# A change to a kernel

A Trainium2 kernel in raw Bass for eight cores. Each change is traced through the code before it is run; then its result is given, and at the end why.

## The inputs

From the reference program:

~~~python
kernel_name = 'mk_conv_preact_d1_conv_nchw64_92bac9'
_drawn_inputs = setup_inputs
def setup_inputs(seed: int = 0):
    np.random.seed(seed)
    _w = jnp.asarray
    def _rec_inputs():
        import jax
        import jax.numpy as jnp
        _gk = jax.random.key(seed)
        x = -0.000125 + 0.9999 * jax.random.normal(jax.random.fold_in(_gk, 1), (8, 64, 256, 256), jnp.float32)
        return x
    x = _rec_inputs()
    def _L0_conv_setup():
        import jax, jax.numpy as jnp
        import numpy as np
        P = 4
        key = jax.random.key(seed)
        k = jax.random.split(key, 6)
        B, C, H, W, HID = (8, 64, 256, 256, 256)
        return {'x': jax.random.normal(k[0], (B, C, H, W), dtype=jnp.float32), 'w1': jax.random.normal(k[1], (HID, C), dtype=jnp.float32) * 0.05, 'b1': jax.random.normal(k[2], (HID,), dtype=jnp.float32) * 0.05, 'w2': jax.random.normal(k[3], (C, HID), dtype=jnp.float32) * 0.05, 'b2': jax.random.normal(k[4], (C,), dtype=jnp.float32) * 0.05, 'cweight': jax.random.normal(k[5], (P, P // 2 + 1, C, 2), dtype=jnp.float32)}
    _L0_conv_all = _L0_conv_setup()
    _L0_conv_in = {k: v for k, v in _L0_conv_all.items() if k in ('w1', 'b1', 'w2', 'b2', 'cweight', )}
    del _L0_conv_all
    return {
        "x": x,
        "L0_conv_w1": _L0_conv_in["w1"],
        "L0_conv_b1": _L0_conv_in["b1"],
        "L0_conv_w2": _L0_conv_in["w2"],
        "L0_conv_b2": _L0_conv_in["b2"],
        "L0_conv_cweight": _L0_conv_in["cweight"],
    }
def setup_inputs(seed=0):
    import zlib
    import numpy as np
    out = dict(_drawn_inputs(seed))
    spreads = {}
    factors = {}
    for name, (base, spread) in spreads.items():
        noise = np.random.default_rng([zlib.crc32(name.encode()), seed]).standard_normal(out[name].shape)
        drawn = base * np.exp(spread * noise) if base else spread * noise
        out[name] = jnp.asarray(drawn.astype(out[name].dtype))
    for name, factor in factors.items():
        out[name] = (out[name] * factor).astype(out[name].dtype)
    return out
~~~

## The kernel

This version passes the check below.

~~~python
from contextlib import ExitStack
import numpy as np
import concourse.bass as bass
from concourse import mybir
F32 = mybir.dt.float32
F32R = mybir.dt.float32r
ALU = mybir.AluOpType
ACT = mybir.ActivationFunctionType
B, C, H, W, HID = 8, 64, 256, 256, 256
CORES = B
PATCH = 4
POS = PATCH * PATCH
EPS = 1e-5
P = 128
KH = HID // P
NI = 2
CW = 512
CHUNKS = H // PATCH
SQ = 32
BLK = CW // SQ
CH, CL = C // SQ, SQ
BATCH = 8
BATCHES = CHUNKS // BATCH
N = BATCH * BLK
GROUP = CW // N
GROUPS = CL // GROUP
PAIRS = GROUPS // 2
STAT = 6
FREQS = PATCH * (PATCH // 2 + 1) * 2 * 2
SEL = NI * CH * 2
FILTER_LOADS = 4
WEIGHT_LOADS = 4
LOADS = [(c, 4) for c in range(0, CHUNKS - 4, 4)] + [(c, 2) for c in range(CHUNKS - 4, CHUNKS, 2)]
WARM = 16
RING = 3
IN_FLIGHT = 4
def filter_tables():
    alpha = np.zeros((CH, FREQS, NI, CH, POS, 2))
    beta = np.zeros((CH, FREQS, POS))
    r, s = np.divmod(np.arange(POS), PATCH)
    f = 0
    for u in range(PATCH):
        for v in range(PATCH // 2 + 1):
            angle = 2 * np.pi * (u * r + v * s) / PATCH
            k = (2 if v == 1 else 1) / POS
            cos, sin = np.round(np.cos(angle)), np.round(np.sin(angle))
            for one, two in ((cos, cos), (sin, sin), (-cos, sin), (sin, cos)):
                for ch in range(CH):
                    alpha[ch, f, :, ch] = k * one[None, :, None]
                    beta[ch, f] = two
                f += 1
    return alpha.reshape(CH * FREQS, P), beta.reshape(CH * FREQS, POS)
def selections():
    i, ch, _, p = np.indices((NI, CH, POS, 2)).reshape(4, P)
    return np.stack([(i == a) & (ch == b) & (p == c)
                     for a in range(NI) for b in range(CH) for c in range(2)], axis=1)
def program(nc, x, xo, w1t, b1t, w2t, b2t, cwt, alphas, betas, sels, out):
    ctx = ExitStack()
    with ctx:
        def sb(name, shape, dt=F32):
            return ctx.enter_context(nc.sbuf_tensor(name, shape, dt))
        def ps(name, shape):
            return ctx.enter_context(nc.psum_tensor(name, shape, F32))
        def sem(name):
            return ctx.enter_context(nc.semaphore(name))
        image = sb("image", [P, CHUNKS, CW])
        xhi = sb("xhi", [P, RING, CW], F32R)
        xlo = sb("xlo", [P, RING, CW], F32R)
        hid = sb("hid", [P, 2, KH, NI, CW])
        ysb = sb("ysb", [P, 2, CW])
        sums = sb("sums", [P, PAIRS, 2, CW])
        wconv = sb("wconv", [P, CL, P])
        w1 = sb("w1", [P, HID])
        w1scaled = sb("w1scaled", [P, HID])
        w1hi = sb("w1hi", [P, HID], F32R)
        w1lo = sb("w1lo", [P, HID], F32R)
        w2 = sb("w2", [P, KH, C])
        b1 = sb("b1", [P, KH])
        b2 = sb("b2", [P, 1])
        cw = sb("cw", [CH * FREQS, CL])
        alpha = sb("alpha", [CH * FREQS, P])
        beta = sb("beta", [CH * FREQS, POS])
        scaled = sb("scaled", [CH * FREQS, CL, POS])
        sel = sb("sel", [P, SEL])
        stats = sb("stats", [P, CHUNKS, STAT])
        mv = sb("mv", [P, 2])
        other = sb("other", [P, 2])
        joined = sb("joined", [P, 2])
        group = sb("group", [P, 2])
        dist = sb("dist", [P, 1])
        nmean = sb("nmean", [P, 1])
        var = sb("var", [P, 1])
        rstd = sb("rstd", [P, 1])
        nhalf = sb("nhalf", [P, 1])
        spare = sb("spare", [P, 1])
        hps = ps("hps", [P, KH, NI, CW])
        yps = ps("yps", [P, 2, CW])
        zps = ps("zps", [P, 2, CW])
        filter_in = sem("filter_in")
        weights_in = sem("weights_in")
        x_in = [sem(f"x_in{n}") for n in range(IN_FLIGHT)]
        xo_in = [sem(f"xo_in{n}") for n in range(PAIRS)]
        x_out = [sem(f"x_out{n}") for n in range(PAIRS)]
        scaled_ready = sem("scaled_ready")
        taps_ready = sem("taps_ready")
        wconv_ready = sem("wconv_ready")
        nmean_ready = sem("nmean_ready")
        var_ready = sem("var_ready")
        rstd_ready = sem("rstd_ready")
        nhalf_ready = sem("nhalf_ready")
        w1_scaled = sem("w1_scaled")
        w1_cut = sem("w1_cut")
        hi_ready = sem("hi_ready")
        staged = sem("staged")
        mm1_done = sem("mm1_done")
        gelu_done = sem("gelu_done")
        mm2_done = sem("mm2_done")
        ycopied = sem("ycopied")
        transposed = sem("transposed")
        z_ready = sem("z_ready")
        z_added = sem("z_added")
        def turned(c):
            return image[:, c].rearrange("p (l b) -> p b l", b=BLK)
        def channel(b, l):
            return image[:, b * BATCH:(b + 1) * BATCH, l * BLK:(l + 1) * BLK]
        block = ctx.enter_context(nc.Block())
        @block.sync
        def _(sp):
            def load(piece):
                first, chunks = LOADS[piece]
                of = slice(first, first + chunks)
                sp.dma_start(image[:, of], x[:, of]).then_inc(x_in[piece % IN_FLIGHT], 16)
            def load_sums(n):
                sp.dma_start(sums[:, n % PAIRS], xo[:, n]).then_inc(xo_in[n % PAIRS], 16)
            for piece in range(IN_FLIGHT):
                load(piece)
            for piece in range(IN_FLIGHT, len(LOADS)):
                sp.wait_ge(x_in[piece % IN_FLIGHT], 16 * (piece // IN_FLIGHT))
                load(piece)
            for n in range(PAIRS):
                load_sums(n)
            pairs = BATCHES * PAIRS
            for n in range(pairs):
                sp.wait_ge(z_added, 2 * n + 2)
                sp.dma_start(out[:, n], sums[:, n % PAIRS]).then_inc(x_out[n % PAIRS], 16)
                before = n - 1
                if 0 <= before < pairs - PAIRS:
                    sp.wait_ge(x_out[before % PAIRS], 16 * (before // PAIRS + 1))
                    load_sums(before + PAIRS)
            for k in range(PAIRS):
                sp.wait_ge(x_out[k], 16 * BATCHES)
        @block.gpsimd
        def _(pool):
            pool.wait_ge(filter_in, 16 * FILTER_LOADS)
            nc.gpsimd.tensor_tensor(scaled[:], cw[:].unsqueeze(2).broadcast_to([CH * FREQS, CL, POS]),
                                    beta[:].unsqueeze(1).broadcast_to([CH * FREQS, CL, POS]),
                                    ALU.mult).then_inc(scaled_ready, 1)
            pool.wait_ge(nhalf_ready, 1)
            pool.wait_ge(var_ready, 1)
            nc.gpsimd.tensor_tensor(rstd[:], var[:], nhalf[:], ALU.pow).then_inc(rstd_ready, 1)
            pool.wait_ge(w1_scaled, 1)
            nc.gpsimd.tensor_tensor(w1lo[:], w1scaled[:], w1hi[:].bitcast(F32), ALU.subtract).then_inc(w1_cut, 1)
        @block.scalar
        def _(act):
            def gelu(c, k):
                act.wait_ge(mm1_done, KH * c + k + 1)
                nc.scalar.activation(hid[:, c % 2, k], hps[:, k], ACT.Gelu,
                                     bias=b1[:, k:k + 1]).then_inc(gelu_done, 1)
            def copy_y(c):
                act.wait_ge(mm2_done, c + 1)
                if c >= 2:
                    act.wait_ge(transposed, c - 1)
                nc.scalar.activation(ysb[:, c % 2], yps[:, c % 2], ACT.Identity,
                                     bias=b2[:, 0:1]).then_inc(ycopied, 1)
            for dst, src in ((cw, cwt), (beta, betas), (alpha, alphas), (sel, sels)):
                act.dma_start(dst[:], src).then_inc(filter_in, 16)
            for dst, src in ((w1, w1t), (w2, w2t), (b1, b1t), (b2, b2t)):
                act.dma_start(dst[:], src).then_inc(weights_in, 16)
            act.wait_ge(nhalf_ready, 1)
            nc.scalar.activation(spare[:], nhalf[:], ACT.Gelu)
            act.wait_ge(filter_in, 16 * FILTER_LOADS)
            act.wait_ge(taps_ready, 1)
            taps = zps[:, 0].rearrange("p (l o) -> p l o", o=POS)
            places = wconv[:].rearrange("p l (a o q) -> p a q l o", a=NI * CH, o=POS)
            for n in range(SEL):
                last = nc.scalar.activation(places[:, n // 2, n % 2], taps, ACT.Copy, scale=sel[:, n:n + 1])
            last.then_inc(wconv_ready, 1)
            act.wait_ge(weights_in, 16 * WEIGHT_LOADS)
            act.wait_ge(rstd_ready, 1)
            nc.scalar.activation(w1hi[:], w1[:], ACT.Copy, scale=rstd[:, 0:1])
            nc.scalar.activation(w1scaled[:], w1[:], ACT.Copy, scale=rstd[:, 0:1]).then_inc(w1_scaled, 1)
            for k in range(KH):
                gelu(0, k)
            for c in range(CHUNKS):
                if c + 1 < CHUNKS:
                    for k in range(KH):
                        gelu(c + 1, k)
                copy_y(c)
        @block.vector
        def _(dve):
            V = nc.vector
            def moments():
                def join(out, one, two, scale):
                    V.tensor_scalar(dist[:], one[:, 0:1], two[:, 0:1], scale, ALU.subtract, ALU.mult)
                    V.tensor_tensor(out[:], one[:], two[:], ALU.add)
                    dve.drain()
                    V.scalar_tensor_tensor(out[:, 1:2], dist[:], dist[:], out[:, 1:2], ALU.mult, ALU.add)
                    dve.drain()
                dve.drain()
                V.bn_aggr(mv[:], stats[:].rearrange("p u s -> p (u s)"))
                dve.drain()
                V.tensor_copy(other[0:C], mv[C:P])
                V.tensor_copy(other[C:P], mv[0:C])
                dve.drain()
                join(joined, mv, other, 0.5 ** 0.5)
                V.stream_shuffle(other[:], joined[:], [m ^ 1 for m in range(32)])
                dve.drain()
                join(group, joined, other, 0.5)
                V.tensor_scalar(var[:], group[:, 1:2], 0.25, EPS, ALU.mult, ALU.add).then_inc(var_ready, 1)
                V.tensor_scalar(nmean[:], group[:, 0:1], -0.25, None, ALU.mult).then_inc(nmean_ready, 1)
            def stage(c):
                if c == 0:
                    dve.wait_ge(nmean_ready, 1)
                if c >= RING:
                    dve.wait_ge(mm1_done, KH * (c - RING + 1))
                V.tensor_scalar(xhi[:, c % RING], image[:, c], nmean[:], None, ALU.add).then_inc(hi_ready, 1)
                dve.wait_ge(hi_ready, c + 1)
                V.scalar_tensor_tensor(xlo[:, c % RING], image[:, c], nmean[:], xhi[:, c % RING].bitcast(F32),
                                       ALU.add, ALU.subtract).then_inc(staged, 1)
            def transpose(c):
                dve.wait_ge(ycopied, c + 1)
                V.transpose(turned(c), ysb[:, c % 2]).then_inc(transposed, 1)
            def add_x(n):
                dve.wait_ge(z_ready, n + 1)
                if n % 2 == 0:
                    dve.wait_ge(xo_in[n // 2 % PAIRS], 16 * (n // 2 // PAIRS + 1))
                part = sums[:, n // 2 % PAIRS, n % 2]
                V.tensor_tensor(part, zps[:, n % 2], part, ALU.add).then_inc(z_added, 1)
            V.memset(nhalf[:], -0.5).then_inc(nhalf_ready, 1)
            for piece, (first, chunks) in enumerate(LOADS):
                dve.wait_ge(x_in[piece % IN_FLIGHT], 16 * (piece // IN_FLIGHT + 1))
                for c in range(first, first + chunks):
                    V.bn_stats(stats[:, c], image[:, c])
            moments()
            for c in range(RING):
                stage(c)
            for c in range(CHUNKS):
                if c > BATCH:
                    add_x(c - BATCH - 1)
                if c + RING < CHUNKS:
                    stage(c + RING)
                transpose(c)
            for n in range(CHUNKS - BATCH - 1, CHUNKS):
                add_x(n)
        @block.tensor
        def _(pe):
            T = nc.tensor
            def mm1(c, k):
                if k == 0:
                    pe.wait_ge(staged, c + 1)
                if c:
                    pe.wait_ge(gelu_done, KH * (c - 1) + k + 1)
                terms = ((w1hi, xhi), (w1hi, xlo), (w1lo, xhi))
                for t, (w, v) in enumerate(terms):
                    for i in range(NI):
                        rows = slice(i * C, (i + 1) * C)
                        last = T.matmul(hps[:, k, i], w[rows, k * P:(k + 1) * P], v[rows, c % RING],
                                        start=t == 0, stop=t == len(terms) - 1)
                last.then_inc(mm1_done, 1)
            def mm2(c, k):
                pe.wait_ge(gelu_done, KH * c + k + 1)
                if c >= 2 and k == 0:
                    pe.wait_ge(ycopied, c - 1)
                for i in range(NI):
                    last = T.matmul(yps[i * C:(i + 1) * C, c % 2], w2[:, k], hid[:, c % 2, k, i],
                                    start=k == 0, stop=k == KH - 1)
                if k == KH - 1:
                    last.then_inc(mm2_done, 1)
            def convolve(n):
                b, g = divmod(n, GROUPS)
                if g == 0:
                    pe.wait_ge(transposed, BATCH * (b + 1))
                if n >= 2:
                    pe.wait_ge(z_added, n - 1)
                for j in range(GROUP):
                    last = T.matmul(zps[:, n % 2, j * N:(j + 1) * N], wconv[:, g * GROUP + j],
                                    channel(b, g * GROUP + j), start=True, stop=True)
                last.then_inc(z_ready, 1)
            pe.wait_ge(filter_in, 16 * FILTER_LOADS)
            pe.wait_ge(scaled_ready, 1)
            T.matmul(zps[:, 0], alpha[:], scaled[:].rearrange("p l o -> p (l o)"),
                     start=True, stop=True).then_inc(taps_ready, 1)
            pe.wait_ge(wconv_ready, 1)
            last_load = len(LOADS) - 1
            pe.wait_ge(x_in[last_load % IN_FLIGHT], 16 * (last_load // IN_FLIGHT + 1))
            for _ in range(WARM):
                T.matmul(hps[:, 0, 0, 0:P], wconv[:, 0], wconv[:, 1], start=True, stop=True)
            pe.wait_ge(weights_in, 16 * WEIGHT_LOADS)
            pe.wait_ge(w1_cut, 1)
            for k in range(KH):
                mm1(0, k)
            for c in range(CHUNKS):
                if c + 1 < CHUNKS:
                    for k in range(KH):
                        mm1(c + 1, k)
                for k in range(KH):
                    mm2(c, k)
                if c >= BATCH:
                    convolve(c - BATCH)
            for n in range(CHUNKS - BATCH, CHUNKS):
                convolve(n)
def kernel(x, L0_conv_w1, L0_conv_b1, L0_conv_w2, L0_conv_b2, L0_conv_cweight):
    import concourse.bacc as bacc
    from concourse.bass_utils import run_bass_kernel_spmd
    w1t = np.asarray(L0_conv_w1).T
    alphas, betas = filter_tables()
    by_freq = np.asarray(L0_conv_cweight).reshape(PATCH, PATCH // 2 + 1, CH, CL, 2).transpose(2, 0, 1, 4, 3)
    shared = {
        "w1t": np.concatenate([w1t] * NI),
        "b1t": np.asarray(L0_conv_b1).reshape(KH, P).T,
        "w2t": np.asarray(L0_conv_w2).T.reshape(KH, P, C).transpose(1, 0, 2),
        "b2t": np.concatenate([np.asarray(L0_conv_b2)] * NI)[:, None],
        "cwt": np.repeat(by_freq.reshape(CH * FREQS // 2, CL), 2, axis=0),
        "alphas": alphas.astype(np.float32),
        "betas": betas.astype(np.float32),
        "sels": selections().astype(np.float32),
    }
    shared = {name: np.ascontiguousarray(a) for name, a in shared.items()}
    tiled = np.asarray(x).reshape(B, CH, CL, BATCHES, BATCH, PATCH, NI, BLK, 2, PATCH)
    placed = tiled.transpose(0, 6, 1, 2, 3, 4, 7, 5, 9, 8).reshape(B, P, CHUNKS, CW)
    onto = tiled.transpose(0, 6, 1, 5, 9, 8, 3, 2, 4, 7).reshape(B, P, BATCHES * PAIRS, 2, CW)
    maps = [{"x": np.ascontiguousarray(placed[b]), "xo": np.ascontiguousarray(onto[b]), **shared} for b in range(B)]
    nc = bacc.Bacc("TRN2", target_bir_lowering=False, num_devices=CORES)
    args = [nc.dram_tensor(name, a.shape, mybir.dt.from_np(a.dtype), kind="ExternalInput").ap()
            for name, a in maps[0].items()]
    out = nc.dram_tensor("out", (P, BATCHES * PAIRS, 2, CW), F32, kind="ExternalOutput").ap()
    program(nc, *args, out)
    result = run_bass_kernel_spmd(nc, maps, core_ids=list(range(CORES)))
    sums = np.stack([core["out"] for core in result.results])
    sums = sums.reshape(B, NI, CH, PATCH, PATCH, 2, BATCHES, CL, BATCH, BLK)
    return np.ascontiguousarray(sums.transpose(0, 2, 7, 6, 8, 3, 1, 9, 5, 4)).reshape(B, C, H, W)
~~~

## The check

Each version is built for the chip and then run in the instruction-level simulator with its race detector on. The run must end, and the outputs must be finite and agree with the reference within bounds. A version can fail by a data race, a semaphore race, a deadlock, NaN or inf, wrong values, a read of memory that it has not written, or a refusal by the build. The simulator fills memory that was never written with NaN and refuses most reads of bytes that still belong to an earlier tile.

## Change 1, to the kernel above

~~~diff
--- before.py
+++ after.py
@@ -24,10 +24,12 @@
 N = BATCH * BLK
 GROUP = CW // N
 GROUPS = CL // GROUP
+HALVES = 2
 PAIRS = GROUPS // 2
+SUMS = 4
 STAT = 6
 FREQS = PATCH * (PATCH // 2 + 1) * 2 * 2
-SEL = NI * CH * 2
+SEL = CH * 2
 FILTER_LOADS = 4
 WEIGHT_LOADS = 4
 LOADS = [(c, 4) for c in range(0, CHUNKS - 4, 4)] + [(c, 2) for c in range(CHUNKS - 4, CHUNKS, 2)]
@@ -51,9 +53,8 @@
                 f += 1
     return alpha.reshape(CH * FREQS, P), beta.reshape(CH * FREQS, POS)
 def selections():
-    i, ch, _, p = np.indices((NI, CH, POS, 2)).reshape(4, P)
-    return np.stack([(i == a) & (ch == b) & (p == c)
-                     for a in range(NI) for b in range(CH) for c in range(2)], axis=1)
+    _, ch, _, p = np.indices((NI, CH, POS, 2)).reshape(4, P)
+    return np.stack([(ch == a) & (p == b) for a in range(CH) for b in range(2)], axis=1)
 def program(nc, x, xo, w1t, b1t, w2t, b2t, cwt, alphas, betas, sels, out):
     ctx = ExitStack()
     with ctx:
@@ -68,8 +69,8 @@
         xlo = sb("xlo", [P, RING, CW], F32R)
         hid = sb("hid", [P, 2, KH, NI, CW])
         ysb = sb("ysb", [P, 2, CW])
-        sums = sb("sums", [P, PAIRS, 2, CW])
-        wconv = sb("wconv", [P, CL, P])
+        sums = sb("sums", [P, SUMS, 2, CW])
+        wconv = sb("wconv", [P, CL, C])
         w1 = sb("w1", [P, HID])
         w1scaled = sb("w1scaled", [P, HID])
         w1hi = sb("w1hi", [P, HID], F32R)
@@ -95,12 +96,12 @@
         spare = sb("spare", [P, 1])
         hps = ps("hps", [P, KH, NI, CW])
         yps = ps("yps", [P, 2, CW])
-        zps = ps("zps", [P, 2, CW])
+        zps = ps("zps", [P, NI, 2, CW // 2])
         filter_in = sem("filter_in")
         weights_in = sem("weights_in")
         x_in = [sem(f"x_in{n}") for n in range(IN_FLIGHT)]
-        xo_in = [sem(f"xo_in{n}") for n in range(PAIRS)]
-        x_out = [sem(f"x_out{n}") for n in range(PAIRS)]
+        xo_in = [sem(f"xo_in{n}") for n in range(SUMS)]
+        x_out = [sem(f"x_out{n}") for n in range(SUMS)]
         scaled_ready = sem("scaled_ready")
         taps_ready = sem("taps_ready")
         wconv_ready = sem("wconv_ready")
@@ -121,8 +122,8 @@
         z_added = sem("z_added")
         def turned(c):
             return image[:, c].rearrange("p (l b) -> p b l", b=BLK)
-        def channel(b, l):
-            return image[:, b * BATCH:(b + 1) * BATCH, l * BLK:(l + 1) * BLK]
+        def channel(b, l, i):
+            return image[i * C:(i + 1) * C, b * BATCH:(b + 1) * BATCH, l * BLK:(l + 1) * BLK]
         block = ctx.enter_context(nc.Block())
         @block.sync
         def _(sp):
@@ -131,24 +132,24 @@
                 of = slice(first, first + chunks)
                 sp.dma_start(image[:, of], x[:, of]).then_inc(x_in[piece % IN_FLIGHT], 16)
             def load_sums(n):
-                sp.dma_start(sums[:, n % PAIRS], xo[:, n]).then_inc(xo_in[n % PAIRS], 16)
+                sp.dma_start(sums[:, n % SUMS], xo[:, n]).then_inc(xo_in[n % SUMS], 16)
             for piece in range(IN_FLIGHT):
                 load(piece)
             for piece in range(IN_FLIGHT, len(LOADS)):
                 sp.wait_ge(x_in[piece % IN_FLIGHT], 16 * (piece // IN_FLIGHT))
                 load(piece)
-            for n in range(PAIRS):
+            for n in range(SUMS):
                 load_sums(n)
             pairs = BATCHES * PAIRS
             for n in range(pairs):
                 sp.wait_ge(z_added, 2 * n + 2)
-                sp.dma_start(out[:, n], sums[:, n % PAIRS]).then_inc(x_out[n % PAIRS], 16)
+                sp.dma_start(out[:, n], sums[:, n % SUMS]).then_inc(x_out[n % SUMS], 16)
                 before = n - 1
-                if 0 <= before < pairs - PAIRS:
-                    sp.wait_ge(x_out[before % PAIRS], 16 * (before // PAIRS + 1))
-                    load_sums(before + PAIRS)
-            for k in range(PAIRS):
-                sp.wait_ge(x_out[k], 16 * BATCHES)
+                if 0 <= before < pairs - SUMS:
+                    sp.wait_ge(x_out[before % SUMS], 16 * (before // SUMS + 1))
+                    load_sums(before + SUMS)
+            for k in range(SUMS):
+                sp.wait_ge(x_out[k], 16 * (pairs // SUMS))
         @block.gpsimd
         def _(pool):
             pool.wait_ge(filter_in, 16 * FILTER_LOADS)
@@ -180,8 +181,8 @@
             nc.scalar.activation(spare[:], nhalf[:], ACT.Gelu)
             act.wait_ge(filter_in, 16 * FILTER_LOADS)
             act.wait_ge(taps_ready, 1)
-            taps = zps[:, 0].rearrange("p (l o) -> p l o", o=POS)
-            places = wconv[:].rearrange("p l (a o q) -> p a q l o", a=NI * CH, o=POS)
+            taps = zps[:, 0].rearrange("p a (l o) -> p (a l) o", o=POS)
+            places = wconv[:].rearrange("p l (a o q) -> p a q l o", a=CH, o=POS)
             for n in range(SEL):
                 last = nc.scalar.activation(places[:, n // 2, n % 2], taps, ACT.Copy, scale=sel[:, n:n + 1])
             last.then_inc(wconv_ready, 1)
@@ -233,9 +234,9 @@
             def add_x(n):
                 dve.wait_ge(z_ready, n + 1)
                 if n % 2 == 0:
-                    dve.wait_ge(xo_in[n // 2 % PAIRS], 16 * (n // 2 // PAIRS + 1))
-                part = sums[:, n // 2 % PAIRS, n % 2]
-                V.tensor_tensor(part, zps[:, n % 2], part, ALU.add).then_inc(z_added, 1)
+                    dve.wait_ge(xo_in[n // 2 % SUMS], 16 * (n // 2 // SUMS + 1))
+                part = sums[:, n // 2 % SUMS, n % 2].rearrange("p (i c) -> p i c", i=NI)
+                V.tensor_tensor(part, zps[:, :, n % 2], part, ALU.add).then_inc(z_added, 1)
             V.memset(nhalf[:], -0.5).then_inc(nhalf_ready, 1)
             for piece, (first, chunks) in enumerate(LOADS):
                 dve.wait_ge(x_in[piece % IN_FLIGHT], 16 * (piece // IN_FLIGHT + 1))
@@ -283,18 +284,21 @@
                 if n >= 2:
                     pe.wait_ge(z_added, n - 1)
                 for j in range(GROUP):
-                    last = T.matmul(zps[:, n % 2, j * N:(j + 1) * N], wconv[:, g * GROUP + j],
-                                    channel(b, g * GROUP + j), start=True, stop=True)
+                    m, h = divmod(j, HALVES)
+                    for i in range(NI):
+                        l = g * GROUP + j
+                        last = T.matmul(zps[h * C:(h + 1) * C, i, n % 2, m * N:(m + 1) * N],
+                                        wconv[i * C:(i + 1) * C, l], channel(b, l, i), start=True, stop=True)
                 last.then_inc(z_ready, 1)
             pe.wait_ge(filter_in, 16 * FILTER_LOADS)
             pe.wait_ge(scaled_ready, 1)
-            T.matmul(zps[:, 0], alpha[:], scaled[:].rearrange("p l o -> p (l o)"),
+            T.matmul(zps[:, 0].rearrange("p a c -> p (a c)"), alpha[:], scaled[:].rearrange("p l o -> p (l o)"),
                      start=True, stop=True).then_inc(taps_ready, 1)
             pe.wait_ge(wconv_ready, 1)
             last_load = len(LOADS) - 1
             pe.wait_ge(x_in[last_load % IN_FLIGHT], 16 * (last_load // IN_FLIGHT + 1))
             for _ in range(WARM):
-                T.matmul(hps[:, 0, 0, 0:P], wconv[:, 0], wconv[:, 1], start=True, stop=True)
+                T.matmul(hps[0:C, 0, 0, 0:P], wconv[:, 0], wconv[:, 1:3].rearrange("p l c -> p (l c)"), start=True, stop=True)
             pe.wait_ge(weights_in, 16 * WEIGHT_LOADS)
             pe.wait_ge(w1_cut, 1)
             for k in range(KH):
@@ -328,7 +332,8 @@
     shared = {name: np.ascontiguousarray(a) for name, a in shared.items()}
     tiled = np.asarray(x).reshape(B, CH, CL, BATCHES, BATCH, PATCH, NI, BLK, 2, PATCH)
     placed = tiled.transpose(0, 6, 1, 2, 3, 4, 7, 5, 9, 8).reshape(B, P, CHUNKS, CW)
-    onto = tiled.transpose(0, 6, 1, 5, 9, 8, 3, 2, 4, 7).reshape(B, P, BATCHES * PAIRS, 2, CW)
+    turned = np.asarray(x).reshape(B, CH, GROUPS, GROUP // HALVES, HALVES, BATCHES, BATCH, PATCH, NI, BLK, 2, PATCH)
+    onto = turned.transpose(0, 4, 1, 7, 11, 10, 5, 2, 8, 3, 6, 9).reshape(B, P, BATCHES * PAIRS, 2, CW)
     maps = [{"x": np.ascontiguousarray(placed[b]), "xo": np.ascontiguousarray(onto[b]), **shared} for b in range(B)]
     nc = bacc.Bacc("TRN2", target_bir_lowering=False, num_devices=CORES)
     args = [nc.dram_tensor(name, a.shape, mybir.dt.from_np(a.dtype), kind="ExternalInput").ap()
@@ -337,5 +342,5 @@
     program(nc, *args, out)
     result = run_bass_kernel_spmd(nc, maps, core_ids=list(range(CORES)))
     sums = np.stack([core["out"] for core in result.results])
-    sums = sums.reshape(B, NI, CH, PATCH, PATCH, 2, BATCHES, CL, BATCH, BLK)
-    return np.ascontiguousarray(sums.transpose(0, 2, 7, 6, 8, 3, 1, 9, 5, 4)).reshape(B, C, H, W)
+    sums = sums.reshape(B, HALVES, CH, PATCH, PATCH, 2, BATCHES, GROUPS, NI, GROUP // HALVES, BATCH, BLK)
+    return np.ascontiguousarray(sums.transpose(0, 2, 7, 9, 1, 6, 10, 3, 8, 11, 5, 4)).reshape(B, C, H, W)
~~~

### Trace

1. Hunks in order.
 - Constants: `HALVES = 2`, `SUMS = 4`, `SEL = CH * 2` = 4.
 - `selections()` drops the image-half index; `sel` is [128, 4].
 - `sums` is [128, SUMS, 2, 512]; `wconv` shrinks to [128, 32, 64].
 - `zps` becomes [128, NI, 2, 256].
 - `xo_in` and `x_out` are counted by SUMS.
 - `channel(b, l, i)` takes 64 partitions.
 - SP sums ring modulo SUMS; the final wait is `16 * (pairs // SUMS)`.
 - `taps` and `places` get new views.
 - `add_x` reads `zps[:, :, n % 2]`.
 - `convolve` issues eight 64x64 matmuls; the taps matmul and the warm matmul get new views.
 - Host: `onto` and the final transpose change.

2. Constants. BLK = 512/32 = 16, BATCH = 8, N = 128, GROUP = 4, GROUPS = 8, PAIRS = 4, BATCHES = 8. SUMS equals PAIRS, so the ring is unchanged: pairs = 32, final wait 16*8 = 128, equal to the old 16*BATCHES. At n=1, before=0, slot 0 waits x_out >= 16 and loads pair 4; the last reload is before=27, pair 31. `add_x(62)` uses slot 31 % 4 = 3 and waits 16*8; slot 3 is loaded by pairs 3, 7, ..., 31, eight times. The counts agree.

3. Does the filter still get built right? `alpha` gives 128 output rows ordered (i, ch, pos, p), repeated over i. The taps output `zps[:, 0]` is [128, 2, 256], contiguous 512 columns, 2 KiB, one bank. `"p a (l o) -> p (a l) o"` gives 32 l by 16 o with row step 16 throughout, since 16 l's times 16 is 256. `places` splits 64 columns into a=2, o=16, q=2; n=0..3 gives (a,q) = (0,0),(0,1),(1,0),(1,1). `selections` stacks (a,b) in that order. Each column of wconv is written, since 4 writes times 16 o = 64 columns per l. Rows i*64.. hold the same block-diagonal filter for both i. This closes.

4. Operands of the new matmuls. The weights `wconv[i*C:(i+1)*C, l]` are [64, 64] and the moving operand is [64, 8, 16], both starting at partition 0 or 64. The output `zps[h*C:(h+1)*C, i, n % 2, m*N:(m+1)*N]` is 64 partitions by 128 columns, beginning at partition 0 or 64. Row tile i and column tile h match the start partitions, and each output stays in bank i. Warm: weights [128, 64], moving [128, 128], output `hps[0:C, 0, 0, 0:P]` is [64, 128]; all 3 l slots are written before `wconv_ready`. Legal.

5. Two row tiles at once: the Trainium skill's PSUM page says that two matmuls of different row tiles must not write one bank at the same time. Here i is the first free dimension of zps: i=0 takes bytes 0 to 2047, i=1 bytes 2048 to 4095 of zps. Row tile 0 always writes the first bank and row tile 64 the second. That hazard is closed by the `i` index in the output.

6. has_written: each matmul is `start=True, stop=True`, and nothing adds to an earlier column range. Clearing the bits of the other half of the bank changes no data. Values are safe.

7. Layout. j = 2m + h, l = 4g + 2m + h. Output partitions are (h, ch, r, s, q), columns (i, m, batch, blk). The host reshape `B, HALVES, CH, PATCH, PATCH, 2, BATCHES, GROUPS, NI, GROUP // HALVES, BATCH, BLK` matches. The transpose 0,2,7,9,1,6,10,3,8,11,5,4 gives ch, (g,m,h), (batches,batch,r), (i,blk,q,s), which is C, H, W as `tiled` splits them. `onto` picks 0,4,1,7,11,10,5,2,8,3,6,9 = B,h,ch,r,s,q,batches,g,i,m,batch,blk: the same order. `part` splits 512 into i by 256, matching [128, 2, 256] of `zps[:, :, n % 2]`. Values agree.

8. Now the double buffer of zps. Formerly `zps[:, n % 2]` was a whole bank, so even n and odd n sat in different banks. Now n % 2 chooses columns 0..255 or 256..511 inside each bank, and i chooses the bank. So every convolve(n) writes both zps banks, and every add_x(n) reads both banks, all four quadrants. Does anything keep convolve(n) away from add_x(n-1)?

9. The PE waits: `if n >= 2: pe.wait_ge(z_added, n - 1)`. For n=1 there is no such wait; for n=57 it is z_added >= 56, meaning add_x(0..55) have completed. add_x(56) waits z_ready >= 57, which convolve(56) raises. So once convolve(56) is done, add_x(56) reads banks 0 and 1, columns 0..255, while convolve(57) writes banks 0 and 1, columns 256..511. In the tail `for n in range(CHUNKS - BATCH, CHUNKS): convolve(n)` nothing lies between them on PE, so they overlap.

10. Could another wait order them in the steady loop? convolve(n) is in PE trip c = n+8. Before it, mm1(c+1) needs staged >= c+2; stage(c+1) is in DVE trip c-2, after add_x(n-3). mm2(c) needs `ycopied` >= c-1. At g == 0, `transposed` >= c, from transpose(c-1), in DVE trip c-1 after add_x(n-2). add_x(n-1) runs in DVE trip c. No wait reaches it. The pair is unordered for n=1, n=30 and n=57 alike.

11. Is that a fault though no byte is shared? The Trainium skill's PSUM page states that a TensorE write and a VectorE read in one bank and quadrant at the same time raise a collision even at disjoint columns, and that guarding must go by bank, not address. Bank and quadrant both coincide here. In bytes alone the two halves are disjoint, so a detector that compares only addresses would see nothing; the check counts a PSUM bank conflict as a race.

12. Other places: the taps reads by ScalarE finish before `wconv_ready`, which PE awaits before the first convolve. PSUM totals 4 + 2 + 2 = 8 banks. SBUF shrinks. No deadlock: the waits keep their old counts.

13. Weighing: layout, filter and rings close. What stays open is the zps double buffer sharing its banks between the PE write of convolve(n) and the VectorE read of add_x(n-1), unordered on every trip and practically certain to overlap in the tail. The forecast is a PSUM bank conflict, with some chance that it goes unnoticed because the columns are disjoint.

Verdict before the run: it fails with a data race (chance of passing: 20 in 100).

### Result

The version failed with a data race.

~~~text
PsumBankConflict: PSUM bank conflict (core 0): DVE READ(zps) and the earlier PE WRITE(zps) both use PSUM bank 6, partitions 0-31, and nothing orders them: the earlier instruction is PE instruction #198 and engine DVE is only synchronized with PE instructions through #181.
Prior Instruction I-1598 :  PE Matmult out=[dt.float32@zps_set+256:[[1024, 64], [1, 128]]] in=[dt.float32@image_set+64:[[32768, 64], [512, 8], [1, 16]], dt.float32@wconv_set+256:[[2048, 64], [1, 64]]] start_tensor_calc=True stop_tensor_calc=True tile_size=(64, 64) tile_position=(0, 0) 
Current Instruction I-857 : DVE TensorTensor wait:S[xo_in0]>=16 out=[dt.float32@sums_set:[[4096, 128], [1, 512]]] in=[dt.float32@zps_set:[[1024, 128], [512, 2], [1, 256]], dt.float32@sums_set:[[4096, 128], [1, 512]]] op=AluOpType.add  update:S[z_added]++1
~~~

## Trying a fix

Steps 8 to 10 found this fault. PE #198 writes zps offset 256, the first matmul of convolve(1); I-857 is add_x(0), reading offset 0 in bank 6. Since every convolve now fills both banks, convolve(n) must wait for add_x(n-1), so z_added >= n.

~~~diff
--- before.py
+++ after.py
@@ -282,6 +282,6 @@
                 if g == 0:
                     pe.wait_ge(transposed, BATCH * (b + 1))
-                if n >= 2:
-                    pe.wait_ge(z_added, n - 1)
+                if n >= 1:
+                    pe.wait_ge(z_added, n)
                 for j in range(GROUP):
                     m, h = divmod(j, HALVES)
~~~

With z_added >= n, every read of both banks by add_x(n-1) ends before convolve(n) writes. The new risk is a deadlock: convolve(c-8) in PE trip c needs add_x(c-9), the first work of DVE trip c. That needs convolve(c-9) from PE trip c-1, and transpose(c-1) needs only mm2(c-1) through copy_y, so no cycle arises. The row tiles keep separate banks and no space is added; a hidden layout fault is the remaining doubt. Chance of passing: 92 in 100.

The patched version passed the check.

The pass bears out the cause and the wait: `z_added` >= n orders each bank's reads before the next group's writes, which cures the fault in the simulator's check (the patched version was not run on a chip). "fills both banks" is wrong: a group writes 256 of each bank's 512 columns. Given up is the overlap of `convolve(n)` with `add_x(n-1)`, so the `n % 2` column halves no longer buffer anything. No other line needs mending.

## Why change 1 failed

The deciding rule, in the Trainium skill's PSUM page and in the message, counts bank and quadrant, not bytes. By that page, a TensorE write overlapping a VectorE read there raises `PSUM_COLLISION` and can spoil the data read.

On a chip. The sums could come out wrong and the run could end with that error (not run).

Before the change, `zps = ps("zps", [P, 2, CW])` put neighbouring groups in different banks, so a wait two groups behind was enough.

The trace in hindsight. Steps 8 to 10 decided it and hold: both banks are shared, the wait trails by two groups, and no other chain reaches `add_x(n-1)`. Recounted, the middle trip holds: `convolve(n)` runs in PE trip n + 8, `stage(c+1)` follows `add_x(n-3)`, and `transposed` >= c follows only `add_x(n-2)`.

The first result settles step 13's doubt: the detector compares banks, since it reported disjoint columns. The failing version never reached a comparison of values. The patched version did and passed with the same filter, layout, ring counts and host transposes, so it bears out the outcomes of steps 2, 3 and 7.

To carry over. When a change re-lays a double-buffered PSUM tensor, recompute which bank each buffer index lands in. If two buffers share a bank and quadrant, a wait that trails by two groups no longer separates one engine's access to one buffer from another engine's access to the other, even where their columns are disjoint.
